# Group-normalised windowed channel attention with GELU gate, projection and residual

A Trainium2 kernel in raw Bass, and a series of changes to it. Each change is traced through the code, then its result is given.

The kernel splits two image pairs into 16 chunks of 16 rows and runs 64 attention steps, four per chunk, while the fillers of a step prepare the next chunk. TensorE fills two `work` PSUM buffers in the order given by `units()`. ScalarE and VectorE evacuate them, mostly into `z` and `qkv`, and the `full` and `free` semaphores count units per buffer. Within a step, scores, mask, softmax, GELU gate, probability-times-value product and projection pass between TensorE, VectorE and ScalarE through counting semaphores such as `masked`, `gate_biased`, `v_t_done` and `mix_done`. SyncE loads bands into `T`, `seen` and `staged` and stores results after `out_ready`; statistics of the second pair are gathered during the first pair's steps.

## The inputs

The reference program's inputs, by name, type and shape:

~~~text
x: float32 [4, 64, 128, 128]
L0_conv_w_qkv: float32 [192, 64]
L0_conv_b_qkv: float32 [192]
L0_conv_w_dw: float32 [192, 1, 3, 3]
L0_conv_b_dw: float32 [192]
L0_conv_temperature: float32 [4, 1, 1]
L0_conv_w_mlp: float32 [64, 64]
L0_conv_b_mlp: float32 [64]
L0_conv_w_proj: float32 [64, 64]
L0_conv_b_proj: float32 [64]
~~~

## The kernel

This version passes the check below.

~~~python
from contextlib import ExitStack
import numpy as np
import concourse.bass as bass
from concourse import mybir
ALU = mybir.AluOpType
ACT = mybir.ActivationFunctionType
F32 = mybir.dt.float32
AX_X = mybir.AxisListType.X
B, C, H, W = 4, 64, 128, 128
HEADS, WS = 4, 8
HW = WS * WS
QKV = 3 * C
P = 2 * C
PAIRS = B // 2
TAPS = 9
EPS = 1e-5
BAND = 2 * WS
BANDS = H // BAND
CHUNKS = PAIRS * BANDS
COLS = W // WS
HALF = C // 2
NW = 4 * COLS
BATCH = 4
BATCHES = COLS // BATCH
STEPS = CHUNKS * BATCHES
PATCH = WS + 2
NPATCH = PATCH * PATCH
EDGES = 9
K = NPATCH + EDGES
FIXED = 3
WIDE = 2 * BATCH
STAT_ROWS = 512 // W
STATS = H // STAT_ROWS
SPLIT = 16
EDGE_CHUNKS = (1, BANDS - 1, BANDS, BANDS + 1, CHUNKS - 1)
NEG = -3.0e38
TAP_ROWS = 32
PX = 4
def units():
    order = [("build", n) for n in range(HW // PX)] + [("mean", 0), ("var", 0)]
    order += [("mix", 0, g) for g in range(COLS)] + [("dw", 0, v) for v in range(3 * HALF // SPLIT)]
    for i in range(STEPS):
        order += fillers(i)
    return {name: at for at, name in enumerate(order)}
def fillers(i):
    n, a = i // BATCHES + 1, i % BATCHES
    if n == CHUNKS:
        return []
    if a < 2:
        fill = [("mix", n, g) for g in range(8 * a, 8 * a + 8)]
    else:
        fill = [("dw", n, v) for v in range(3 * (a - 2), 3 * (a - 2) + 3)]
    if (n, a) == (BANDS - 1, 0):
        fill += [("mean", 1)]
    if (n, a) == (BANDS - 1, 1):
        fill += [("var", 1)]
    return fill
def build(nc, x, taps, hot, edges, weights, out):
    with ExitStack() as ctx:
        def sb(name, shape, dt=F32):
            return ctx.enter_context(nc.sbuf_tensor(name, shape, dt))
        def psum(name, shape):
            return ctx.enter_context(nc.psum_tensor(name, shape, F32))
        def sem(name):
            return ctx.enter_context(nc.semaphore(name))
        z = sb("z", [P, QKV, NW])
        dw = sb("dw", [P, QKV, HW])
        qkv = sb("qkv", [P, 2, 3, NW, HALF])
        staged = sb("staged", [P, 2, BAND, W])
        T = sb("T", [P, BAND + 2, W + 2])
        patches = sb("patches", [P, 2, COLS, NPATCH])
        seen = sb("seen", [P, 2, BAND // 2, W])
        scores = sb("scores", [P, WIDE, C])
        probs_t = sb("probs_t", [P, WIDE, C])
        v_t = sb("v_t", [P, BATCH * P])
        gate = sb("gate", [P, 2, BATCH, HW])
        mixed = sb("mixed", [P, 2, BATCH, HW])
        neg_max = sb("neg_max", [P, WIDE])
        total = sb("total", [P, WIDE])
        inv_total = sb("inv_total", [P, WIDE])
        stats = sb("stats", [P, STATS, 6])
        mean_var = sb("mean_var", [P, 2])
        small = sb("small", [P, 8])
        zeros = sb("zeros", [P, 2 * (BAND + 2)])
        norm = sb("norm", [P, PAIRS, 2])
        sizes = (P, P, HW, 2 * P, QKV, C, HW, 1)
        consts = sb("consts", [P, sum(sizes)])
        at = [sum(sizes[:n]) for n in range(len(sizes) + 1)]
        ident, group_mean, mlp, proj, w1, other_head, b_mlp, b_proj = (
            consts[:, at[n]:at[n + 1]] for n in range(len(sizes)))
        tap_w = sb("tap_w", [P, 3, QKV])
        hot_b = z[0:TAP_ROWS].rearrange("p c w -> p (c w)")[:, 0:HW * K].rearrange("p (x k) -> p x k", k=K)
        loaded = qkv[:].rearrange("p a k w c -> p (a k w c)").rearrange("p (r w) -> p r w", w=W)
        first = [loaded[:, n * BAND:(n + 1) * BAND] for n in range(6)] + [staged[:, n] for n in range(2)]
        work = [psum("work0", [P, 2, 512]), psum("work1", [P, 2, 512])]
        pair_ps = psum("pair_ps", [P, 2, 512])
        turn_ps, proj_ps = pair_ps[:, 0], pair_ps[:, 1]
        score_ps = psum("score_ps", [P, 2, 512])
        gate_ps = score_ps[:, :, BATCH * C:]
        x_in = [sem(f"x_in{n}") for n in range(BANDS)]
        consts_in = sem("consts_in")
        taps_in = sem("taps_in")
        edges_in = sem("edges_in")
        t_in = sem("t_in")
        seen_in = [sem("seen_in0"), sem("seen_in1")]
        staged_in = [sem("staged_in0"), sem("staged_in1")]
        stored = [sem("stored0"), sem("stored1")]
        zeroed = sem("zeroed")
        taps_ready = sem("taps_ready")
        full = [sem("full0"), sem("full1")]
        free = [sem("free0"), sem("free1")]
        chain = sem("chain")
        first_copied = sem("first_copied")
        aggregated = sem("aggregated")
        centred = sem("centred")
        deviated = sem("deviated")
        seen_done = sem("seen_done")
        patches_ready = sem("patches_ready")
        gate_done = sem("gate_done")
        scores_done = sem("scores_done")
        v_t_done = sem("v_t_done")
        mix_done = sem("mix_done")
        proj_done = sem("proj_done")
        masked = sem("masked")
        max_ready = sem("max_ready")
        shifted = sem("shifted")
        exp_ready = sem("exp_ready")
        total_ready = sem("total_ready")
        inv_ready = sem("inv_ready")
        probs_ready = sem("probs_ready")
        probs_t_ready = sem("probs_t_ready")
        v_t_ready = sem("v_t_ready")
        gate_biased = sem("gate_biased")
        gate_ready = sem("gate_ready")
        table_loaded = sem("table_loaded")
        mixed_ready = sem("mixed_ready")
        out_ready = sem("out_ready")
        number = units()
        halves = x.rearrange("(j b) c h w -> j (b c) h w", j=PAIRS)
        bands = out.rearrange("(j b) c h w -> j (b c) h w", j=PAIRS)
        def wait_full(engine, unit):
            engine.wait_ge(full[number[unit] % 2], number[unit] // 2 + 1)
        def wait_free(engine, unit):
            engine.wait_ge(free[number[unit] % 2], number[unit] // 2 + 1)
        def buffer(unit):
            return number[unit] % 2
        def band_rows(n):
            top = (n % BANDS) * BAND - 1
            return max(top, 0), min(top + BAND + 2, H), max(-top, 0)
        def evacuate_mix(engine, copy, n, g):
            unit = ("mix", n, g)
            wait_full(engine, unit)
            copy(z[0:NPATCH, :, 4 * g:4 * g + 4].rearrange("p c (b t) -> p c b t", t=2),
                 work[buffer(unit)][0:NPATCH, :, 0:2 * QKV].rearrange("p t (b c) -> p c b t", b=2)
                 ).then_inc(free[buffer(unit)], 1)
        def evacuate_dw(engine, copy, n, v):
            unit = ("dw", n, v)
            if n > 1:
                engine.wait_ge(v_t_done, (n - 1) * BATCHES)
            wait_full(engine, unit)
            kind, at = kind_of(v)
            copy(qkv[:, n % 2, kind, :, at:at + SPLIT],
                 work[buffer(unit)][:].rearrange("p a (c w) -> p w (a c)", w=NW)
                 ).then_inc(free[buffer(unit)], 1)
        def kind_of(v):
            return (2, 0, 1)[v // (HALF // SPLIT)], v % (HALF // SPLIT) * SPLIT
        block = ctx.enter_context(nc.Block())
        @block.sync
        def _(sp):
            def load_t(n):
                sp.wait_ge(patches_ready, n)
                lo, hi, to = band_rows(n)
                sp.dma_start(T[:, to:to + hi - lo, 1:1 + W], halves[n // BANDS, :, lo:hi, :]).then_inc(t_in, 16)
            def prefill(n):
                if n < 2:
                    sp.wait_ge(seen_done, 2 * BANDS)
                else:
                    sp.wait_ge(stored[n % 2], (n // 2) * 16)
                rows = slice((n % BANDS) * BAND, (n % BANDS + 1) * BAND)
                sp.dma_start(staged[:, n % 2], halves[n // BANDS, :, rows, :]).then_inc(staged_in[n % 2], 16)
            def load_seen(h):
                if h >= 2:
                    sp.wait_ge(seen_done, 2 * BANDS + h - 1)
                rows = slice(h * (BAND // 2), (h + 1) * (BAND // 2))
                sp.dma_start(seen[:, h % 2], halves[1, :, rows, :]).then_inc(seen_in[h % 2], 16)
            def mark_edges(n):
                wait_full(sp, ("dw", n - 1, 5))
                which = 0 if n % BANDS == 0 else 2 if n % BANDS == BANDS - 1 else 1
                sp.dma_start(z[NPATCH + FIXED:K].rearrange("p c w -> p (c w)"),
                             edges[which, FIXED:]).then_inc(edges_in, 16)
            def store(n):
                sp.wait_ge(out_ready, (n + 1) * BATCHES)
                rows = slice((n % BANDS) * BAND, (n % BANDS + 1) * BAND)
                sp.dma_start(bands[n // BANDS, :, rows, :], staged[:, n % 2]).then_inc(stored[n % 2], 16)
            for n in range(BANDS):
                sp.dma_start(first[n], halves[0, :, n * BAND:(n + 1) * BAND, :]).then_inc(x_in[n], 16)
            prefill(0)
            prefill(1)
            load_t(1)
            load_seen(0)
            load_seen(1)
            for n in range(CHUNKS):
                if n + 1 in EDGE_CHUNKS:
                    mark_edges(n + 1)
                if n < 4:
                    load_seen(4 * n + 2)
                if n:
                    store(n - 1)
                    if n + 1 < CHUNKS:
                        prefill(n + 1)
                if n < 4:
                    load_seen(4 * n + 3)
                if n + 2 < CHUNKS:
                    load_t(n + 2)
                if n < 3:
                    load_seen(4 * n + 4)
                    load_seen(4 * n + 5)
            last = CHUNKS - 1
            for a in range(BATCHES):
                sp.wait_ge(out_ready, last * BATCHES + a + 1)
                columns = slice(a * BATCH * WS, (a + 1) * BATCH * WS)
                sp.dma_start(bands[PAIRS - 1, :, H - BAND:H, columns],
                             staged[:, last % 2, :, columns]).then_inc(stored[last % 2], 16)
            sp.wait_ge(stored[0], 16 * (CHUNKS // 2))
            sp.wait_ge(stored[1], 16 * (CHUNKS // 2 - 1 + BATCHES))
        @block.gpsimd
        def _(pool):
            nc.gpsimd.memset(zeros[:], 0.0).then_inc(zeroed, 1)
        @block.scalar
        def _(act):
            act.dma_start(tap_w[0:TAP_ROWS], taps).then_inc(taps_in, 16)
            act.dma_start(hot_b, hot).then_inc(taps_in, 16)
            act.dma_start(consts[:], weights).then_inc(consts_in, 16)
            act.dma_start(z[NPATCH:K].rearrange("p c w -> p (c w)"), edges[0]).then_inc(edges_in, 16)
            def copy(to, of):
                return nc.scalar.activation(to, of, ACT.Copy)
            def evacuate_build(n):
                unit = ("build", n)
                wait_full(act, unit)
                copy(dw[0:K, :, n * PX:(n + 1) * PX].rearrange("p c (a x) -> p a x c", a=2),
                     work[buffer(unit)][0:K, :, 0:2 * QKV].rearrange("p a (x c) -> p a x c", x=2)
                     ).then_inc(free[buffer(unit)], 1)
            def deviation(pair):
                wait_free(act, ("var", pair))
                nc.scalar.activation(small[:, 3:4], small[:, 2:3], ACT.Sqrt).then_inc(deviated, 1)
            def exponent(i):
                act.wait_ge(shifted, i + 1)
                nc.scalar.activation(scores[:], scores[:], ACT.Exp).then_inc(exp_ready, 1)
            def v_up(i):
                act.wait_ge(v_t_done, i + 1)
                if i:
                    act.wait_ge(mix_done, i)
                nc.scalar.activation(v_t[:], turn_ps, ACT.Copy).then_inc(v_t_ready, 1)
            def gelu(i):
                act.wait_ge(gate_biased, i + 1)
                nc.scalar.activation(gate[:], gate[:], ACT.Gelu).then_inc(gate_ready, 1)
                if i:
                    act.wait_ge(table_loaded, i)
                nc.scalar.activation(small[:, 7:8], zeros[:, 0:1], ACT.Exp).then_inc(table_loaded, 1)
            for n in range(HW // PX):
                evacuate_build(n)
            act.wait_ge(x_in[0], 16)
            act.wait_ge(x_in[1], 16)
            copy(T[:, 1:, 1:1 + W], loaded[:, 0:BAND + 1]).then_inc(first_copied, 1)
            deviation(0)
            act.wait_ge(zeroed, 1)
            for g in range(0, COLS, 2):
                evacuate_mix(act, copy, 0, g)
            for v in range(0, 6, 2):
                evacuate_dw(act, copy, 0, v)
            for i in range(STEPS):
                n, a = i // BATCHES + 1, i % BATCHES
                more = n < CHUNKS
                if more and a < 2:
                    evacuate_mix(act, copy, n, 8 * a)
                    evacuate_mix(act, copy, n, 8 * a + 1)
                if more and a >= 2:
                    evacuate_dw(act, copy, n, 3 * a - 6)
                exponent(i)
                if more and a < 2:
                    evacuate_mix(act, copy, n, 8 * a + 2)
                    evacuate_mix(act, copy, n, 8 * a + 3)
                if more and a >= 2:
                    evacuate_dw(act, copy, n, 3 * a - 5)
                v_up(i)
                if more and a < 2:
                    evacuate_mix(act, copy, n, 8 * a + 4)
                if (n, a) == (BANDS - 1, 2):
                    deviation(1)
                gelu(i)
        @block.vector
        def _(dve):
            links = [0]
            def copy(to, of):
                return nc.vector.tensor_copy(to, of)
            def link(ins):
                links[0] += 1
                ins.then_inc(chain, 1)
                dve.wait_ge(chain, links[0])
            def aggregate(pair):
                dve.wait_ge(seen_done, 2 * BANDS * (pair + 1))
                nc.vector.bn_aggr(mean_var[:], stats[:].rearrange("p n k -> p (n k)")).then_inc(aggregated, 1)
            def centre(pair):
                unit = ("mean", pair)
                wait_full(dve, unit)
                mean = norm[:, pair, 0:1]
                nc.vector.tensor_copy(mean, work[buffer(unit)][:, 0, 0:1]).then_inc(free[buffer(unit)], 1)
                wait_free(dve, unit)
                link(nc.vector.tensor_tensor(small[:, 0:1], mean_var[:, 0:1], mean, ALU.subtract))
                nc.vector.scalar_tensor_tensor(small[:, 1:2], small[:, 0:1], small[:, 0:1], mean_var[:, 1:2],
                                               op0=ALU.mult, op1=ALU.add).then_inc(centred, 1)
            def variance(pair):
                unit = ("var", pair)
                wait_full(dve, unit)
                nc.vector.tensor_scalar(small[:, 2:3], work[buffer(unit)][:, 0, 0:1], EPS, None,
                                        ALU.add).then_inc(free[buffer(unit)], 1)
            def normaliser(pair):
                dve.wait_ge(deviated, pair + 1)
                link(nc.vector.reciprocal(small[:, 4:5], small[:, 3:4]))
                link(nc.vector.scalar_tensor_tensor(small[:, 5:6], small[:, 4:5], small[:, 4:5], small[:, 2:3],
                                                    op0=ALU.mult, op1=ALU.mult))
                link(nc.vector.tensor_scalar(small[:, 5:6], small[:, 5:6], -0.5, 1.5, ALU.mult, ALU.add))
                link(nc.vector.tensor_tensor(norm[:, pair, 1:2], small[:, 4:5], small[:, 5:6], ALU.mult))
            def pad(edge, pair):
                size = edge.shape[1] * edge.shape[2]
                over = zeros[:, 0:size] if size <= 2 * (BAND + 2) else zeros[:, 0:1].to_broadcast([P, size])
                over = over.rearrange("p (r c) -> p r c", r=edge.shape[1])
                link(nc.vector.tensor_scalar(edge, over, norm[:, pair, 0:1], None, ALU.add))
            def normalise(n):
                pair, band = n // BANDS, n % BANDS
                if n:
                    dve.wait_ge(t_in, n * 16)
                else:
                    dve.wait_ge(zeroed, 1)
                    dve.wait_ge(first_copied, 1)
                if band == 0:
                    pad(T[:, :, 0:W + 2:W + 1], pair)
                    pad(T[:, 0:1, :], pair)
                if band == BANDS - 1:
                    pad(T[:, BAND + 1:, :], pair)
                if n:
                    wait_full(dve, ("mix", n - 1, COLS - 1))
                for b in range(2):
                    rows = T[:, b * WS:b * WS + PATCH, :]
                    line = rows.ap[1][0]
                    windows = bass.AP(rows.tensor, rows.offset, [rows.ap[0], [WS, COLS], [line, PATCH], [1, PATCH]])
                    last = nc.vector.tensor_scalar(patches[:, b].rearrange("p w (r c) -> p w r c", r=PATCH), windows,
                                                   norm[:, pair, 0:1], norm[:, pair, 1:2], ALU.subtract, ALU.mult)
                last.then_inc(patches_ready, 1)
            def look(h):
                dve.wait_ge(seen_in[h % 2], (h // 2 + 1) * 16)
                for r in range(2):
                    last = nc.vector.bn_stats(stats[:, 2 * h + r], seen[:, h % 2, 4 * r:4 * r + 4])
                last.then_inc(seen_done, 1)
            def mix(i):
                dve.wait_ge(mix_done, i + 1)
                dve.wait_ge(gate_ready, i + 1)
                if i:
                    dve.wait_ge(proj_done, i)
                nc.vector.tensor_tensor(mixed[:].rearrange("p b g y -> p b (g y)"), pair_ps[:, :, 0:BATCH * HW],
                                        gate[:].rearrange("p b g y -> p b (g y)"), ALU.mult).then_inc(mixed_ready, 1)
            def scores_up(i):
                dve.wait_ge(scores_done, i + 1)
                if i:
                    dve.wait_ge(probs_t_ready, i)
                over = [P, 2, BATCH, C]
                nc.vector.tensor_tensor(scores[:].rearrange("p (h g) d -> p h g d", h=2),
                                        score_ps[:, :, 0:BATCH * C].rearrange("p h (g d) -> p h g d", d=C),
                                        other_head.unsqueeze(1).unsqueeze(1).to_broadcast(over),
                                        ALU.add).then_inc(masked, 1)
                dve.wait_ge(masked, i + 1)
                nc.vector.tensor_reduce(neg_max[:], scores[:], AX_X, ALU.max, negate=True).then_inc(max_ready, 1)
                dve.wait_ge(max_ready, i + 1)
                nc.vector.tensor_tensor(scores[:], scores[:], neg_max[:].unsqueeze(2).to_broadcast([P, WIDE, C]),
                                        ALU.add).then_inc(shifted, 1)
            def gate_up(i):
                dve.wait_ge(gate_done, i + 1)
                if i:
                    dve.wait_ge(mixed_ready, i)
                nc.vector.tensor_tensor(
                    gate[:], gate_ps.rearrange("p b (g y) -> p b g y", y=HW),
                    b_mlp.unsqueeze(1).unsqueeze(1).to_broadcast([P, 2, BATCH, HW]), ALU.add).then_inc(gate_biased, 1)
            def divide(i):
                dve.wait_ge(exp_ready, i + 1)
                nc.vector.tensor_reduce(total[:], scores[:], AX_X, ALU.add).then_inc(total_ready, 1)
                dve.wait_ge(total_ready, i + 1)
                nc.vector.reciprocal(inv_total[:], total[:]).then_inc(inv_ready, 1)
                dve.wait_ge(inv_ready, i + 1)
                nc.vector.tensor_tensor(scores[:], scores[:], inv_total[:].unsqueeze(2).to_broadcast([P, WIDE, C]),
                                        ALU.mult).then_inc(probs_ready, 1)
            def turn(i):
                dve.wait_ge(probs_ready, i + 1)
                if i:
                    dve.wait_ge(mix_done, i)
                nc.vector.transpose(probs_t[:].rearrange("p w d -> p (w d)"),
                                    scores[:].rearrange("p w d -> p (w d)")).then_inc(probs_t_ready, 1)
            def residual(i):
                n, a = i // BATCHES, i % BATCHES
                dve.wait_ge(proj_done, i + 1)
                dve.wait_ge(staged_in[n % 2], (n // 2 + 1) * 16)
                to = staged[:, n % 2, :, a * BATCH * WS:(a + 1) * BATCH * WS]
                nc.vector.scalar_tensor_tensor(to, proj_ps.rearrange("p (r c) -> p r c", r=BAND),
                                               b_proj, to, op0=ALU.add, op1=ALU.add).then_inc(out_ready, 1)
            dve.wait_ge(taps_in, 16 * 2)
            wide = tap_w[0:TAP_ROWS]
            nc.vector.tensor_tensor(wide[:, 0], wide[:, 0], wide[:, 1], ALU.mult).then_inc(taps_ready, 1)
            dve.wait_ge(taps_ready, 1)
            nc.vector.tensor_tensor(wide[:, 0], wide[:, 0], wide[:, 2], ALU.mult).then_inc(taps_ready, 1)
            for n in range(BANDS):
                dve.wait_ge(x_in[n], 16)
                for r in range(BAND // STAT_ROWS):
                    last = nc.vector.bn_stats(stats[:, n * (BAND // STAT_ROWS) + r],
                                              first[n][:, r * STAT_ROWS:(r + 1) * STAT_ROWS])
                last.then_inc(seen_done, 2)
            dve.wait_ge(consts_in, 16)
            aggregate(0)
            centre(0)
            variance(0)
            normaliser(0)
            normalise(0)
            for g in range(1, COLS, 2):
                evacuate_mix(dve, copy, 0, g)
            normalise(1)
            for v in range(1, 6, 2):
                evacuate_dw(dve, copy, 0, v)
            for i in range(STEPS):
                n, a = i // BATCHES + 1, i % BATCHES
                if i:
                    mix(i - 1)
                if (n, a) == (BANDS - 1, 1):
                    centre(1)
                if (n, a) == (BANDS - 1, 2):
                    variance(1)
                scores_up(i)
                gate_up(i)
                divide(i)
                turn(i)
                if n < CHUNKS and a >= 2:
                    evacuate_dw(dve, copy, n, 3 * a - 4)
                if i:
                    residual(i - 1)
                if i < 2 * BANDS:
                    look(i)
                if i == 2 * BANDS:
                    aggregate(1)
                if (n, a) == (BANDS - 1, 2):
                    normaliser(1)
                if a == 2 and n + 1 < CHUNKS:
                    normalise(n + 1)
                if n < CHUNKS and a < 2:
                    for g in range(8 * a + 5, 8 * a + 8):
                        evacuate_mix(dve, copy, n, g)
            mix(STEPS - 1)
            residual(STEPS - 1)
        @block.tensor
        def _(pe):
            def take(unit):
                if number[unit] > 1:
                    pe.wait_ge(free[buffer(unit)], number[unit] // 2)
                return work[buffer(unit)]
            def build_dw(n):
                unit = ("build", n)
                to = take(unit)
                for m in range(PX):
                    last = nc.tensor.matmul(to[0:K, m // 2, m % 2 * QKV:(m % 2 + 1) * QKV], hot_b[:, n * PX + m, :],
                                            tap_w[0:TAP_ROWS, 0], start=True, stop=True)
                last.then_inc(full[buffer(unit)], 1)
            def group_mean_of(pair):
                unit = ("mean", pair)
                to = take(unit)
                pe.wait_ge(aggregated, pair + 1)
                nc.tensor.matmul(to[:, 0, 0:1], group_mean, mean_var[:, 0:1], start=True,
                                 stop=True).then_inc(full[buffer(unit)], 1)
            def group_var_of(pair):
                unit = ("var", pair)
                to = take(unit)
                pe.wait_ge(centred, pair + 1)
                nc.tensor.matmul(to[:, 0, 0:1], group_mean, small[:, 1:2], start=True,
                                 stop=True).then_inc(full[buffer(unit)], 1)
            def mix_channels(n, g):
                unit = ("mix", n, g)
                to = take(unit)
                if g == 0:
                    pe.wait_ge(patches_ready, n + 1)
                for b in range(2):
                    for t in range(2):
                        image = slice(t * C, (t + 1) * C)
                        last = nc.tensor.matmul(
                            to[0:NPATCH, t, b * QKV:(b + 1) * QKV],
                            patches[image, b, g], w1[image],
                            start=True, stop=True)
                last.then_inc(full[buffer(unit)], 1)
            def depthwise(n, v):
                unit = ("dw", n, v)
                to = take(unit)
                if v == 0:
                    wait_free(pe, ("build", HW // PX - 2))
                    wait_free(pe, ("build", HW // PX - 1))
                    wait_free(pe, ("mix", n, COLS - 2))
                    wait_free(pe, ("mix", n, COLS - 1))
                    pe.wait_ge(edges_in, 16 * (1 + sum(n >= m for m in EDGE_CHUNKS)))
                kind, at = kind_of(v)
                for m in range(SPLIT):
                    for h in range(2):
                        c = kind * C + h * HALF + at + m
                        last = nc.tensor.matmul(to[h * HW:(h + 1) * HW, m // 8, m % 8 * NW:(m % 8 + 1) * NW],
                                                dw[0:K, c, :], z[0:K, c, :], start=True, stop=True)
                last.then_inc(full[buffer(unit)], 1)
            def fill(units):
                for unit in units:
                    if unit[0] == "mix":
                        mix_channels(*unit[1:])
                    elif unit[0] == "dw":
                        depthwise(*unit[1:])
                    elif unit[0] == "mean":
                        group_mean_of(unit[1])
                    else:
                        group_var_of(unit[1])
            def qkv_of(n):
                wait_free(pe, ("dw", n, 4))
                wait_free(pe, ("dw", n, 5))
            def windows(i, g):
                at = 4 * (i % BATCHES * BATCH + g)
                return qkv[:, i // BATCHES % 2, :, at:at + 4].rearrange("p k w c -> p k (w c)")
            def side(b, h):
                return slice((h ^ b) * HW, (h ^ b) * HW + HW)
            def score(i):
                if i:
                    pe.wait_ge(masked, i)
                    pe.wait_ge(gate_biased, i)
                for g in range(BATCH):
                    q, k = windows(i, g)[:, 0], windows(i, g)[:, 1]
                    for b in range(2):
                        pair = slice(b * C, (b + 1) * C)
                        for h in range(2):
                            rows = slice(h * HW, (h + 1) * HW)
                            last = nc.tensor.matmul(score_ps[pair, h, g * C:(g + 1) * C], q[rows, pair], k[rows, pair],
                                                    start=True, stop=True)
                last.then_inc(scores_done, 1)
            def gates(i):
                pe.wait_ge(masked, i + 1)
                for g in range(BATCH):
                    for b in range(2):
                        for h in range(2):
                            rows = slice(h * HW, (h + 1) * HW)
                            last = nc.tensor.matmul(gate_ps[side(b, h), b, g * HW:(g + 1) * HW],
                                                    windows(i, g)[rows, 2, b * C:(b + 1) * C], mlp[rows],
                                                    start=True, stop=True)
                last.then_inc(gate_done, 1)
            def turn_v(i):
                if i:
                    pe.wait_ge(mixed_ready, i)
                for g in range(BATCH):
                    last = nc.tensor.transpose(pair_ps[:, 0, g * P:(g + 1) * P], windows(i, g)[:, 2], ident)
                last.then_inc(v_t_done, 1)
            def apply_probs(i):
                pe.wait_ge(v_t_ready, i + 1)
                pe.wait_ge(probs_t_ready, i + 1)
                if i:
                    pe.wait_ge(out_ready, i)
                for g in range(BATCH):
                    for h in range(2):
                        at = slice((2 * g + h) * HW, (2 * g + h + 1) * HW)
                        for b in range(2):
                            rows = slice(b * C, (b + 1) * C)
                            last = nc.tensor.matmul(pair_ps[side(b, h), b, g * HW:(g + 1) * HW],
                                                    probs_t[rows, h * BATCH + g, :], v_t[rows, at],
                                                    start=True, stop=True)
                last.then_inc(mix_done, 1)
            def project(i):
                pe.wait_ge(mixed_ready, i + 1)
                for b in range(2):
                    last = nc.tensor.matmul(proj_ps[:, b * 4 * HW:(b + 1) * 4 * HW], proj[:, b * P:(b + 1) * P],
                                            mixed[:, b].rearrange("p g (r c) -> p r g c", c=WS),
                                            start=True, stop=True)
                last.then_inc(proj_done, 1)
            pe.wait_ge(taps_in, 16 * 2)
            pe.wait_ge(taps_ready, 2)
            for n in range(HW // PX):
                build_dw(n)
            pe.wait_ge(consts_in, 16)
            group_mean_of(0)
            group_var_of(0)
            for g in range(COLS):
                mix_channels(0, g)
            for v in range(6):
                depthwise(0, v)
            for i in range(STEPS):
                units_now = fillers(i)
                cut = (2, 4, 6) if i % BATCHES < 2 else (1, 3, 3)
                if i % BATCHES == 0:
                    qkv_of(i // BATCHES)
                score(i)
                fill(units_now[:cut[0]])
                gates(i)
                fill(units_now[cut[0]:cut[1]])
                if i:
                    project(i - 1)
                turn_v(i)
                fill(units_now[cut[1]:cut[2]])
                apply_probs(i)
                fill(units_now[cut[2]:])
            project(STEPS - 1)
_ORDER = ("x", "taps", "hot", "edges", "weights")
def _hot():
    hot = np.zeros((TAP_ROWS, HW, K), np.float32)
    for y in range(WS):
        for x in range(WS):
            at = hot[:, y * WS + x]
            for tap in range(TAPS):
                dy, dx = divmod(tap, 3)
                at[tap, (y + dy) * PATCH + x + dx] = 1
                left, right = x == 0 and dx == 0, x == WS - 1 and dx == 2
                top, bottom = y == 0 and dy == 0, y == WS - 1 and dy == 2
                at[TAPS + tap, NPATCH:] = (1, -left, -right, -top, -bottom, top and left, top and right,
                                           bottom and left, bottom and right)
            at[2 * TAPS, NPATCH] = 1
    return hot.reshape(TAP_ROWS, HW * K)
def _edges():
    w = np.arange(NW)
    g, b = w // 4, w // 2 % 2
    rows = []
    for at in range(3):
        left, right = g == 0, g == COLS - 1
        top, bottom = (b == 0) & (at == 0), (b == 1) & (at == 2)
        rows.append(np.stack([w >= 0, left, right, top, bottom, top & left, top & right, bottom & left,
                              bottom & right]))
    return np.repeat(np.stack(rows)[:, :, None].astype(np.float32), QKV, 2).reshape(3, EDGES, QKV * NW)
def _other_head():
    head = np.arange(P) % C // (C // HEADS)
    return np.where(head[:, None] == head[None, :C], 0.0, NEG).astype(np.float32)
def kernel(x, L0_conv_w_qkv, L0_conv_b_qkv, L0_conv_w_dw, L0_conv_b_dw, L0_conv_temperature, L0_conv_w_mlp,
           L0_conv_b_mlp, L0_conv_w_proj, L0_conv_b_proj):
    import concourse.bacc as _bacc
    from concourse.bass_utils import run_bass_kernel_spmd as _run
    def everywhere(row):
        return np.broadcast_to(row, (P, row.size))
    w_qkv, w_dw = np.asarray(L0_conv_w_qkv), np.asarray(L0_conv_w_dw).reshape(QKV, TAPS)
    b_qkv, b_dw = np.asarray(L0_conv_b_qkv), np.asarray(L0_conv_b_dw)
    f = w_qkv.dtype
    none = np.zeros((TAP_ROWS - 2 * TAPS - 1, QKV), f)
    ones = np.ones((TAPS, QKV), f)
    per_head = np.repeat(np.asarray(L0_conv_temperature).reshape(HEADS), C // HEADS)
    temper = np.concatenate([per_head, np.ones(2 * C, f)])
    chan = np.arange(P)
    group = (0.5 * (chan[:, None] // 2 == chan[None, :] // 2)).astype(f)
    w_proj = np.asarray(L0_conv_w_proj)
    proj = np.zeros((2, 2, HALF, 2, 2, C), f)
    for b in range(2):
        for h in range(2):
            for t in range(2):
                proj[h ^ b, t, :, b, t] = w_proj[:, h * HALF:(h + 1) * HALF].T
    arrays = {
        "x": np.asarray(x),
        "taps": np.concatenate([
            np.concatenate([w_dw.T, w_dw.T, b_dw[None], none]),
            np.concatenate([ones, np.broadcast_to(b_qkv, (TAPS, QKV)), ones[:1], none]),
            np.broadcast_to(temper, (TAP_ROWS, QKV))], 1),
        "hot": _hot(),
        "edges": _edges(),
        "weights": np.concatenate([
            np.eye(P, dtype=f), group, np.concatenate([np.asarray(L0_conv_w_mlp).T] * 2),
            proj.reshape(P, 2 * P), np.concatenate([w_qkv.T] * 2), _other_head(),
            everywhere(np.asarray(L0_conv_b_mlp)), np.concatenate([np.asarray(L0_conv_b_proj)] * 2).reshape(P, 1)], 1),
    }
    nc = _bacc.Bacc("TRN2", target_bir_lowering=False, num_devices=1)
    given, args = {}, []
    for name in _ORDER:
        a = np.ascontiguousarray(arrays[name])
        given[f"in_{name}"] = a
        args.append(nc.dram_tensor(f"in_{name}", a.shape, mybir.dt.from_np(a.dtype), kind="ExternalInput").ap())
    args.append(nc.dram_tensor("out_y", (B, C, H, W), F32, kind="ExternalOutput").ap())
    build(nc, *args)
    return _run(nc, [given], core_ids=[0]).results[0]["out_y"]
~~~

## The check

Each version is built for the chip and then run in the instruction-level simulator with its race detector on. The run must end, and the outputs must be finite and agree with the reference within bounds. A version can fail by a data race (a PSUM bank conflict among them), a semaphore race, a deadlock, NaN or inf, wrong values, a read of memory that it has not written, or a refusal by the build. The simulator fills memory that was never written with NaN and refuses most reads of bytes that still belong to an earlier tile.

## Change 1, to the kernel above

~~~diff
--- before.py
+++ after.py
@@ -587,7 +587,7 @@
                 depthwise(0, v)
             for i in range(STEPS):
                 units_now = fillers(i)
-                cut = (2, 4, 6) if i % BATCHES < 2 else (1, 3, 3)
+                cut = (2, 4, 6) if i % BATCHES < 2 else (1, 2, 3)
                 if i % BATCHES == 0:
                     qkv_of(i // BATCHES)
                 score(i)
~~~

In steps with `a >= 2`, the third depthwise unit on TensorE moves from before `project(i - 1)` and `turn_v(i)` to between `turn_v(i)` and `apply_probs(i)`. Two things are to be checked: whether every wait among `take`, `evacuate_dw` and `turn_v` can still be met in the new order, and whether `v_t_done` in `evacuate_dw` still covers the last reads of the `qkv` half it overwrites.

For `n = 1`, `a = 2`, `i = 2` the units are 56, 57 and 58. Unit 58 uses buffer 0, so `take` waits for `free[0]` at 29. The 29th even unit is 56, which ScalarE evacuates before `exponent(i)`. In any such step the first and third unit numbers differ by two, so they share a buffer. `turn_v(2)` waits for `mixed_ready` at 2, from `mix(1)`, which opens VectorE's step. VectorE's `evacuate_dw` waits for `full[0]` at 30, and `residual(1)` stands behind it. `apply_probs(2)` needs that residual's `out_ready`, but `depthwise(1, 2)` still precedes `apply_probs(2)` on TensorE, so no circle closes.

Chunk `n` overwrites the half last used by chunk `n - 2`, in steps `4(n-2)` to `4(n-1) - 1`. `score`, `gates` and `turn_v` read it, and `turn_v` stays the last of the three. Its final transpose brings `v_t_done` to `(n - 1) * BATCHES`, the value awaited. The Trainium skill ("TensorE: Matmul & The Clock Gate") states that matmuls complete in program order, so this count covers all the earlier reads.

Verdict: it passes the check.

Result: the version passed the check.

## Change 2, to the kernel above

This one passes the check and is taken as given; some later changes start from it.

~~~diff
--- before.py
+++ after.py
@@ -443,9 +443,9 @@
                     look(i)
                 if i == 2 * BANDS:
                     aggregate(1)
-                if (n, a) == (BANDS - 1, 2):
+                if (n, a) == (BANDS - 1, 3):
                     normaliser(1)
-                if a == 2 and n + 1 < CHUNKS:
+                if a == 3 and n + 1 < CHUNKS:
                     normalise(n + 1)
                 if n < CHUNKS and a < 2:
                     for g in range(8 * a + 5, 8 * a + 8):
~~~

## Change 3, on top of change 2

~~~diff
--- before.py
+++ after.py
@@ -50,9 +50,9 @@
         fill = [("mix", n, g) for g in range(8 * a, 8 * a + 8)]
     else:
         fill = [("dw", n, v) for v in range(3 * (a - 2), 3 * (a - 2) + 3)]
-    if (n, a) == (BANDS - 1, 0):
+    if (n, a) == (BANDS - 1, 1):
         fill += [("mean", 1)]
-    if (n, a) == (BANDS - 1, 1):
+    if (n, a) == (BANDS - 1, 2):
         fill += [("var", 1)]
     return fill
 def build(nc, x, taps, hot, edges, weights, out):
@@ -285,7 +285,7 @@
                 v_up(i)
                 if more and a < 2:
                     evacuate_mix(act, copy, n, 8 * a + 4)
-                if (n, a) == (BANDS - 1, 2):
+                if (n, a) == (BANDS - 1, 3):
                     deviation(1)
                 gelu(i)
         @block.vector
@@ -427,9 +427,9 @@
                 n, a = i // BATCHES + 1, i % BATCHES
                 if i:
                     mix(i - 1)
-                if (n, a) == (BANDS - 1, 1):
+                if (n, a) == (BANDS - 1, 2):
                     centre(1)
-                if (n, a) == (BANDS - 1, 2):
+                if (n, a) == (BANDS - 1, 3):
                     variance(1)
                 scores_up(i)
                 gate_up(i)
@@ -445,7 +445,7 @@
                     aggregate(1)
                 if (n, a) == (BANDS - 1, 3):
                     normaliser(1)
-                if a == 3 and n + 1 < CHUNKS:
+                if a == 2 and n + 1 < CHUNKS:
                     normalise(n + 1)
                 if n < CHUNKS and a < 2:
                     for g in range(8 * a + 5, 8 * a + 8):
~~~

The pair-1 mean, variance and deviation work moves one step later on all three engines, and `normalise(n + 1)` returns to `a == 2` while `normaliser(1)` stays at `a == 3`. Two things are to be checked: whether `norm[:, 1, 1:2]` is written before `normalise(BANDS)` reads it, and whether `variance(1)` frees its `work` buffer before a `depthwise` unit must take it.

`norm[:, 1, 1:2]` has one writer, the last `link` in `normaliser(1)`, guarded by `(n, a) == (BANDS - 1, 3)`, which is step 27. `normalise(n + 1)` under `a == 2` reaches chunk 8 in step 26, where `pair` is 8 // 8 = 1. `centre(1)`, at the head of step 26, has filled `norm[:, 1, 0:1]`, and the `pad` calls read only that column. The `tensor_scalar` into `patches` then takes `norm[:, pair, 1:2]` as its second scalar. No memset covers `norm`, and pair 0 filled only its own two columns. VectorE's program places the writer one step behind the reader, so the column is read before anything has written it. On a chip chunk 8 would be scaled by whatever SBUF held.

The var unit becomes number 192, in buffer 0. The next unit there is 194, `dw(7, 4)`, whose `take` waits for `free[0]` at 97. `variance(1)` supplies the 97th at the start of step 27, before `scores_up(27)`, which `gates(27)` awaits ahead of that unit. This place holds, but step 26 comes earlier.

Verdict: it reads memory that it has not written, or goes out of bounds.

Result: the version read memory that it had not written, or went out of bounds.

~~~text
RuntimeError: Attempt to read data for sbuf tensor norm (id: 25) accessed memory that's uninitialized
~~~

## Change 4, on top of change 2

~~~diff
--- before.py
+++ after.py
@@ -50,9 +50,9 @@
         fill = [("mix", n, g) for g in range(8 * a, 8 * a + 8)]
     else:
         fill = [("dw", n, v) for v in range(3 * (a - 2), 3 * (a - 2) + 3)]
-    if (n, a) == (BANDS - 1, 0):
+    if (n, a) == (BANDS - 1, 1):
         fill += [("mean", 1)]
-    if (n, a) == (BANDS - 1, 1):
+    if (n, a) == (BANDS - 1, 2):
         fill += [("var", 1)]
     return fill
 def build(nc, x, taps, hot, edges, weights, out):
@@ -285,7 +285,7 @@
                 v_up(i)
                 if more and a < 2:
                     evacuate_mix(act, copy, n, 8 * a + 4)
-                if (n, a) == (BANDS - 1, 2):
+                if (n, a) == (BANDS - 1, 3):
                     deviation(1)
                 gelu(i)
         @block.vector
@@ -427,9 +427,9 @@
                 n, a = i // BATCHES + 1, i % BATCHES
                 if i:
                     mix(i - 1)
-                if (n, a) == (BANDS - 1, 1):
+                if (n, a) == (BANDS - 1, 2):
                     centre(1)
-                if (n, a) == (BANDS - 1, 2):
+                if (n, a) == (BANDS - 1, 3):
                     variance(1)
                 scores_up(i)
                 gate_up(i)
~~~

The pair-1 mean and variance units, with `centre(1)`, `variance(1)` and `deviation(1)`, each move one step later, while `normaliser(1)` and `normalise(n + 1)` stay at `a == 3`. Two things are to be checked: whether `centre(1)` and `variance(1)` free their `work` buffers without a circular wait with `depthwise`, and whether `deviated` reaches 2 before `normaliser(1)` with no wait on later VectorE work.

Chunk 7 now numbers its units 172 to 187 for mix, 188 for mean, 189 to 191 for `dw(7, 0)` to `dw(7, 2)`, 192 for var and 193 to 195 for the rest. `dw(7, 1)`, unit 190, waits for `free[0]` at 95, whose last count comes from `centre(1)`. That call follows only `mix(25)` in VectorE step 26 and precedes `scores_up(26)`, which `gates(26)` awaits before unit 190. Unit 192 closes TensorE step 26, after `apply_probs(26)`. `mix(26)` therefore completes, and `variance(1)` follows it in step 27. Unit 194 waits for `free[0]` at 97, supplied by `variance(1)`, again ahead of `scores_up(27)`. No circle closes.

`deviation(1)` stands in ScalarE step 27 behind `exponent(27)`, the evacuations of units 193 and 194, and `v_up(27)`. Those need `scores_up(27)`, `variance(1)` and, through `turn_v(27)`, `mix(26)`. All three precede `normaliser(1)` in VectorE's step 27. `dw(7, 5)`, ahead of `turn_v(27)`, needs only ScalarE's evacuation of unit 193. `deviated` therefore reaches 2, and `normaliser(1)` then runs before `normalise(8)`.

Verdict: it passes the check.

Result: the version passed the check.

## Change 5, to the kernel above

~~~diff
--- before.py
+++ after.py
@@ -277,6 +277,8 @@
                 if more and a >= 2:
                     evacuate_dw(act, copy, n, 3 * a - 6)
                 exponent(i)
+                if a >= 2:
+                    gelu(i)
                 if more and a < 2:
                     evacuate_mix(act, copy, n, 8 * a + 2)
                     evacuate_mix(act, copy, n, 8 * a + 3)
@@ -287,7 +289,8 @@
                     evacuate_mix(act, copy, n, 8 * a + 4)
                 if (n, a) == (BANDS - 1, 2):
                     deviation(1)
-                gelu(i)
+                if a < 2:
+                    gelu(i)
         @block.vector
         def _(dve):
             links = [0]
@@ -435,10 +438,10 @@
                 gate_up(i)
                 divide(i)
                 turn(i)
+                if i:
+                    residual(i - 1)
                 if n < CHUNKS and a >= 2:
                     evacuate_dw(dve, copy, n, 3 * a - 4)
-                if i:
-                    residual(i - 1)
                 if i < 2 * BANDS:
                     look(i)
                 if i == 2 * BANDS:
~~~

For `a >= 2`, `gelu(i)` moves from the end of the ScalarE step to just after `exponent(i)`, and `residual(i - 1)` moves before VectorE's `evacuate_dw`. Two things are to be checked: whether `gate_biased` reaches `i + 1` without needing a ScalarE evacuation queued behind `gelu(i)`, and whether `proj_done` reaches `i` without needing the `evacuate_dw` now behind `residual(i - 1)`.

For `a >= 2`, ScalarE runs `evacuate_dw` of the first unit, `exponent(i)`, `gelu(i)`, then the second evacuation. `gelu(i)` needs `gate_up(i)`, which needs `gates(i)`. TensorE puts only `score(i)` and the first depthwise unit ahead of `gates(i)`. For `i = 2` that unit is 56, whose buffer was last freed by VectorE's evacuation of unit 54 in step 1. For `i = 3` it is 59, after unit 57, evacuated in ScalarE's preceding step. No evacuation queued behind `gelu(i)` is needed. The guards `if a >= 2` and `if a < 2` give one Gelu per step, so `gate_ready` still equals `i + 1`.

`residual(i - 1)` waits for `proj_done` at `i`. `project(i - 1)` stands behind all three depthwise units. The third shares its buffer with the first, which ScalarE frees before `exponent(i)`, so `project(i - 1)` does not need VectorE's `evacuate_dw` of the third unit. Its `mixed_ready` comes from `mix(i - 1)` at the head of the step. The `staged_in` count was already met by the same chunk's residual in the `a == 1` step.

Verdict: it passes the check.

Result: the version passed the check.
